# Vision tower with patch embedding, selective scan, attention and two MoE layers

A Trainium2 kernel in raw Bass, and a series of changes to it. Each change is traced through the code, then its result is given.

The tower runs five stages on one core: patch tokens, a selective-scan block, a mixture of experts, attention, and a second mixture of experts that stores the output. Each engine has its own program inside an `nc.Block()`, and counted semaphores order the engines against one another. The layer norm ahead of the scan, of attention and of each MoE passes between PE, DVE and ACT through banks 0 to 3 of `PS`, in two token halves. In the MoE stages PE computes router scores in `bank(7)` and each expert's first product in banks 0 to 3, ACT applies the gelu and the exponentials, Pool forms low-order parts of weights and hidden values, and DVE works out the gates. Expert weights stream in through two slots, the first two experts being unrolled as an opening ahead of a loop.

## The inputs

The reference program's inputs, by name, type and shape:

~~~text
x: float32 [16, 3, 96, 96]
L0_tok_ln1_g: float32 [768]
L0_tok_ln1_b: float32 [768]
L0_tok_W_lin: float32 [768, 192]
L0_tok_b_lin: float32 [192]
L0_tok_ln2_g: float32 [192]
L0_tok_ln2_b: float32 [192]
L0_tok_pos_embedding: float32 [1, 37, 192]
L0_tok_cls_token: float32 [1, 1, 192]
L0_attn_W_in: float32 [192, 768]
L0_attn_W_x: float32 [384, 128]
L0_attn_W_dt: float32 [384, 384]
L0_attn_b_dt: float32 [384]
L0_attn_A_log: float32 [64]
L0_attn_D: float32 [384]
L0_attn_W_out: float32 [384, 192]
L0_ffn_gate_weight: float32 [8, 192]
L0_ffn_w1: float32 [8, 192, 768]
L0_ffn_b1: float32 [8, 768]
L0_ffn_w2: float32 [8, 768, 192]
L0_ffn_b2: float32 [8, 192]
L1_attn_w_qkv: float32 [192, 576]
L1_attn_w_out: float32 [192, 192]
L1_attn_b_out: float32 [192]
L1_attn_ln_g: float32 [192]
L1_attn_ln_b: float32 [192]
L1_ffn_Wg: float32 [192, 8]
L1_ffn_W1: float32 [8, 192, 384]
L1_ffn_b1: float32 [8, 384]
L1_ffn_W2: float32 [8, 384, 192]
L1_ffn_b2: float32 [8, 192]
~~~

## The kernel

This version passes the check below. Parts that the changes do not touch are left out, as marked.

~~~python
from contextlib import ExitStack
import concourse.bass as bass
from concourse import mybir
ALU = mybir.AluOpType
ACT = mybir.ActivationFunctionType
F32 = mybir.dt.float32
FR = mybir.dt.float32r
BF16 = mybir.dt.bfloat16
I32 = mybir.dt.int32
AX_X = mybir.AxisListType.X
B, CH, IMG, PATCH = 16, 3, 96, 16
G = IMG // PATCH
N = G * G
T = N + 1
TOK = B * T
D = 192
P = 96
K = D // P
PD = CH * PATCH * PATCH
DI = 2 * D
KI = DI // P
NS = 64
E = 8
NH, HD = 12, 16
HG = 4
NG = NH // HG
EPS = 1e-5
BANK = 512
TT5 = 5
TPAD = TT5 * 128
HALVES = ((0, TOK // 2), (TOK // 2, TOK))
def halves(x):
    return x.rearrange("p (i f) -> p i f", i=2)
ROW_BLIN, ROW_LN2G, ROW_LN2B, ROW_BDT, ROW_D = 0, 2, 4, 6, 10
ROW_BOUT, ROW_LNG, ROW_LNB, ROW_GW, ROW_CLS, ROW_POS = 14, 16, 18, 20, 36, 38
NROWS = ROW_POS + 2 * T
H0, H1 = 768, 384
ROW_B0, ROW_B1 = 0, E * H0 // 128
NROWS_B = ROW_B1 + E * H1 // 128
# ... lines 40 to 42 left out
def layer_norm_pe(pe, s, x, sq, over, mean_ps, var_ps, pieces):
    for p, (a, b) in enumerate(pieces):
        for k in range(K):
            mm = pe.matmul(mean_ps[p][0:P, 0:b - a], over, x[:, k, a:b], start=(k == 0), stop=(k == K - 1))
        mm.then_inc(s["mean"], 1)
    for p, (a, b) in enumerate(pieces):
        pe.wait_ge(s["squared"], s["base"] + p + 1)
        for k in range(K):
            mm = pe.matmul(var_ps[p][0:P, 0:b - a], over, sq[:, k, a:b], start=(k == 0), stop=(k == K - 1))
        mm.then_inc(s["var"], 1)
def layer_norm_act(act, s, xc, sq, std, eps, var_ps, pieces):
    for p, (a, b) in enumerate(pieces):
        act.wait_ge(s["centred"], s["base"] + p + 1)
        act.activation(sq[:, :, a:b], xc[:, :, a:b], ACT.Square).then_inc(s["squared"], 1)
    for p, (a, b) in enumerate(pieces):
        act.wait_ge(s["var"], s["base"] + p + 1)
        act.activation(std[:, a:b], var_ps[p][0:P, 0:b - a], ACT.Sqrt, bias=eps).then_inc(s["std"], 1)
def layer_norm_dve(dve, s, x, xc, std, out, mean_ps, pieces):
    for p, (a, b) in enumerate(pieces):
        dve.wait_ge(s["mean"], s["base"] + p + 1)
        dve.tensor_tensor(xc[:, :, a:b], x[:, :, a:b],
                          mean_ps[p][0:P, 0:b - a].unsqueeze(1).to_broadcast([P, K, b - a]),
                          ALU.subtract).then_inc(s["centred"], 1)
    for p, (a, b) in enumerate(pieces):
        dve.wait_ge(s["std"], s["base"] + p + 1)
        dve.reciprocal(std[:, a:b], std[:, a:b]).then_inc(s["rstd"], 1)
        dve.wait_ge(s["rstd"], s["base"] + p + 1)
        dve.tensor_tensor(out[:, :, a:b], xc[:, :, a:b],
                          std[:, a:b].unsqueeze(1).to_broadcast([P, K, b - a]),
                          ALU.mult).then_inc(s["out"], 1)
def build_tower(nc, A, out):
    with ExitStack() as whole:
        def sem(name):
            return whole.enter_context(nc.semaphore(name))
        def sb_in(ctx, tag=""):
            return lambda name, shape, dt=F32: ctx.enter_context(nc.sbuf_tensor(tag + name, shape, dt))
        sb = sb_in(whole)
        PS = whole.enter_context(nc.psum_tensor("PS", [128, 8 * BANK], F32))
        def bank(i, n=1):
            return PS[:, i * BANK:(i + n) * BANK]
# ... lines 83 to 88 left out
        eps = sb("eps", [128, 1])
        V = sb("V", [P, NROWS])
        VB = sb("VB", [128, NROWS_B])
        xn = sb("xn", [P, K, TPAD])
        xc = sb("xc", [P, K, TOK])
        sq = sb("sq", [P, K, TOK])
        std = sb("std", [P, TOK])
        norm = layer_norm_sems(sem)
        build_tokens(nc, A, sem, sb_in, bank, locals())
        build_scan_block(nc, A, sem, sb_in, bank, locals())
        build_moe(nc, A, sem, sb_in, bank, locals(), layer=0)
        build_attention(nc, A, sem, sb_in, bank, locals())
        build_moe(nc, A, sem, sb_in, bank, locals(), layer=1, out=out)
def build_tokens(nc, A, sem, sb_in, bank, g):
    h, ident, over, ones, eps, V, VB = (g[n] for n in ("h", "ident", "over", "ones", "eps", "V", "VB"))
    xc, sq, std = (g[n] for n in ("xc", "sq", "std"))
    NP = B * N
    pieces = ((0, NP // 2), (NP // 2, NP))
    with ExitStack() as ctx:
        sb = sb_in(ctx)
        img = sb("img", [B * G, CH, PATCH, G, PATCH])
        normed = sb("normed", [B * G, G, CH * PATCH, PATCH])
# ... lines 111 to 141 left out
        L = dict(g["norm"], base=LN2)
        x_v = A["x"].rearrange("b c (g p) w -> b g c (p w)", g=G)
        with nc.Block() as block:
            @block.sync
            def _(sp):
                for c in range(CH):
                    sp.dma_start(img[:, c, :, :, :].rearrange("q p n w -> q (p n w)"), x_v[:, :, c, :]).then_inc(s_img[c], 16)
            @block.gpsimd
            def _(pool):
                pool.memset(ident[:, :], 0.0).then_inc(s_const, 1)
                pool.memset(ones[:, :], 1.0).then_inc(s_const, 1)
                pool.memset(over[:, :], 1.0 / D).then_inc(s_const, 1)
                pool.memset(eps[:, :], EPS).then_inc(s_const, 1)
                pool.wait_ge(s_const, 4)
                pool.affine_select(out=ident[:, :], in_=ident[:, :], compare_op=ALU.not_equal, fill=1.0,
                                   base=0, pattern=[[-1, 128]], channel_multiplier=1).then_inc(s_ident, 1)
            @block.scalar
            def _(act):
# ... lines 160 to 196 left out
                layer_norm_act(act, L, xc, sq, std, eps[0:P, :], [bank(2), bank(3)], pieces)
                act.wait_ge(L["out"], L["base"] + 2)
                for k in range(K):
                    act.activation(y0[:, k, :], y1[:, k, :], ACT.Identity,
# ... lines 201 to 265 left out
def build_scan_block(nc, A, sem, sb_in, bank, g):
# ... lines 267 to 269 left out
    GRP = P // 4
    COLS = GRP * T
    STEPS = DI // 2 // GRP
    ROWS = 2 * 3 * KI
    bc_d = nc.dram_tensor("bc_rows", [B, ROWS, P, T], BF16).ap()
    with ExitStack() as ctx:
# ... lines 276 to 286 left out
        with ExitStack() as ctx2:
# ... lines 288 to 322 left out
            L = dict(g["norm"], base=LN_SCAN)
            with nc.Block() as block:
                @block.sync
                def _(sp):
                    sp.dma_start(w_in[:, :, :], A["L0_attn_W_in"].rearrange("(k p) d -> p k d", p=P)).then_inc(s_w, 16)
                    sp.dma_start(w_dt[:, :, :], A["L0_attn_W_dt"].rearrange("(k p) d -> p k d", p=P)).then_inc(s_w, 16)
                    wx = A["L0_attn_W_x"].rearrange("(k p) d -> p k d", p=P)
                    for u in range(2):
                        sp.dma_start(w_b[:, :, u, :], wx[:, :, 0:NS]).then_inc(s_w, 16)
                        sp.dma_start(w_c[:, :, u, :], wx[:, :, NS:2 * NS]).then_inc(s_w, 16)
                        sp.dma_start(a_neg[u * NS:(u + 1) * NS, :],
                                     A["L0_attn_A_log"].rearrange("(n a) -> n a", a=1)).then_inc(s_al, 16)
                    sp.dma_start(w_out[:, :, :], A["L0_attn_W_out"].rearrange("(k p) d -> p k d", p=P)).then_inc(s_wout, 16)
                @block.gpsimd
                def _(pool):
                    pool.memset(c_diag[:, :, :], 0.0).then_inc(s_cz, 1)
                    pool.memset(sel[:, :, :, :], 0.0).then_inc(s_selz, 1)
                    pool.wait_ge(s_selz, 1)
                    n = 0
                    for part in range(3):
                        for half in range(2):
                            sv = sel[:, :, :, half * NS:(half + 1) * NS]
                            pool.affine_select(out=sv, in_=sv, compare_op=ALU.not_equal, fill=1.0,
                                               base=-(part * KI + 2 * half), pattern=[[-3 * KI, 2], [-1, 2], [0, NS]],
                                               channel_multiplier=1).then_inc(s_sel, 1)
                            n += 1
                            pool.wait_ge(s_sel, n)
                    for m in range(KI):
                        pool.wait_ge(s_lo, m + 1)
                        pool.tensor_tensor(dt[:, m, :], e[:, m, :], dt[:, m, :], ALU.subtract).then_inc(s_cor, 1)
                    for m in range(KI):
                        pool.wait_ge(s_hi, KI + m + 1)
                        pool.tensor_tensor(res[1][:, m, :], dtx[:, m, :], parts[:, 1, 0, m, :], ALU.subtract).then_inc(s_r1, 1)
                    for m in range(KI):
                        pool.wait_ge(s_mid, KI + m + 1)
                        pool.tensor_tensor(parts[:, 1, 2, m, :], res[1][:, m, :], parts[:, 1, 1, m, :], ALU.subtract)
                @block.tensor
                def _(pe):
                    layer_norm_pe(pe, L, h, sq, over[:, :], [bank(0), bank(1)], [bank(2), bank(3)], HALVES)
                    pe.wait_ge(s_w, 6 * 16)
                    def project(grp, lhs, rhs, kk, width):
                        if grp >= 4:
                            if grp - 4 <= 8:
                                pe.wait_ge(s_evd, grp - 3)
                            else:
                                pe.wait_ge(s_eva, grp - 12)
                        for p, (a, b) in enumerate(HALVES):
                            for k in range(kk):
                                mm = pe.matmul(bank(2 * (grp % 4) + p)[0:width, 0:b - a], lhs[:, k, :], rhs[:, k, a:b], start=(k == 0), stop=(k == kk - 1))
                        mm.then_inc(s_pj, 1)
                    pe.wait_ge(L["std"], L["base"] + 2)
                    for p, (a, b) in enumerate(HALVES):
                        pe.wait_ge(L["out"], L["base"] + p + 1)
                        for m in range(KI):
                            for k in range(K):
                                mm = pe.matmul(bank(2 * m + p)[0:P, 0:b - a], w_in[:, k, m * P:(m + 1) * P], xn[:, k, a:b],
                                               start=(k == 0), stop=(k == K - 1))
                            if p:
                                mm.then_inc(s_pj, 1)
                    pe.wait_ge(s_evd, KI)
                    for m in range(KI):
                        project(KI + m, w_dt[:, :, m * P:(m + 1) * P], xp, KI, P)
                    project(8, w_b[:, :, :, :].rearrange("p k u n -> p k (u n)"), xp, KI, 128)
                    project(9, w_c[:, :, :, :].rearrange("p k u n -> p k (u n)"), xp, KI, 128)
                    for m in range(KI):
                        project(10 + m, w_in[:, :, DI + m * P:DI + (m + 1) * P], xn, K, P)
                @block.scalar
                def _(act):
                    layer_norm_act(act, L, xc, sq, std, eps[0:P, :], [bank(2), bank(3)], HALVES)
                    act.wait_ge(s_al, 32)
                    act.activation(a_neg[:, :], a_neg[:, :], ACT.Exp).then_inc(s_ae, 1)
                    act.wait_ge(s_ae, 1)
                    act.mul(a_neg[:, :], a_neg[:, :], -1.0).then_inc(s_a, 1)
                    for m in range(KI):
                        act.wait_ge(s_abs, m + 1)
                        act.activation(e[:, m, :], e[:, m, :], ACT.Exp).then_inc(s_exp, 1)
                    for m in range(KI):
                        act.wait_ge(s_exp, m + 1)
                        act.activation(l[:, m, :], e[:, m, :], ACT.Ln, bias=1.0).then_inc(s_ln, 1)
                    act.wait_ge(s_cz, 1)
                    act.wait_ge(s_pj, 10)
                    act.copy(halves(Cs[:, :]), pair(2)).then_inc(s_eva, 1)
                    for w in range(2):
                        for m in range(KI):
                            act.wait_ge(s_z0 if w == 0 else s_dtx, m + 1)
                            act.copy(parts[:, w, 0, m, :], (dt, dtx)[w][:, m, :]).then_inc(s_hi, 1)
                    for w in range(2):
                        for m in range(KI):
                            act.wait_ge(s_low if w == 0 else s_r1, m + 1)
                            act.copy(parts[:, w, 1, m, :], res[w][:, m, :]).then_inc(s_mid, 1)
                    for m in range(KI):
                        act.wait_ge(s_pj, 11 + m)
                        act.activation(halves(silu[:, m, :]), pair(2 * ((10 + m) % 4))[0:P], ACT.Silu).then_inc(s_eva, 1)
# ... lines 416 to 478 left out
        PST = STEPS - 1
        LEAD = 2
        share = [T * s // STEPS for s in range(STEPS + 1)]
        Y_STEP = 2
# ... lines 483 to 498 left out
        with nc.Block() as block:
            @block.sync
            def _(sp):
                def store(b, slot):
                    sp.dma_start(bc_d[bass.ds(b, 1)].rearrange("a r p t -> p (a r) t"),
                                 parts[:, :, :, :, bass.ds(b * T, T)].rearrange("p w i k t -> p (w i k) t")
                                 ).then_inc(s_wr[slot], 16)
                def load(b, slot):
                    sp.dma_start(rows[:, slot, :], bc_d[bass.ds(b, 1)].rearrange("a r p t -> (a r) (p t)")
                                 ).then_inc(s_rd[slot], 16)
                store(0, 0)
                store(1, 1)
                for b in range(2):
                    sp.wait_ge(s_wr[b], 16)
                    load(b, b)
                    store(b + 2, b)
                with sp.Fori(1, B // 2 - 1) as i:
                    for slot in range(2):
                        sp.wait_ge(s_pdt, STEPS * (2 * i + slot - 1))
                        sp.wait_ge(s_wr[slot], 16 * (i + 1))
                        load(2 * i + slot, slot)
                        store(2 * i + slot + 2, slot)
                for b in range(B - 2, B):
                    sp.wait_ge(s_wr[b % 2], 16 * (b // 2 + 1))
                    sp.wait_ge(s_pdt, STEPS * (b - 1))
                    load(b, b % 2)
            @block.tensor
            def _(pe):
# ... lines 527 to 552 left out
                def project_out(p, images_done):
# ... lines 554 to 559 left out
                    mm.then_inc(s_po, 1)
                def image(b, turn, slot, last=False):
                    first = isinstance(b, int) and b == 0
                    older = not (isinstance(b, int) and b < 2)
# ... lines 564 to 591 left out
            def _(act):
# ... lines 593 to 605 left out
                def copy_x(b, c):
# ... lines 607 to 611 left out
                    else:
                        wait_count(act, s_u, PST * (b - 1) + (c + 5 if c < 3 else c + 1))
                    act.copy(xs[:, c % 4, :], x_ps).then_inc(s_xs, 1)
                def image(b, turn, slot, last=False):
                    for c in range(STEPS):
                        act.wait_ge(s_pdt, STEPS * b + c + 1)
                        d = decay_ps(c).rearrange("p (f t) -> p f t", t=T)[:, :, 1:T]
                        act.activation(d, d, ACT.Exp, scale=a_neg[:, 0:1]).then_inc(s_da, 1)
                        if c == Y_STEP - 1 and not (isinstance(b, int) and b < 2):
                            copy_y(b - 2, slot)
# ... lines 622 to 635 left out
            def _(pool):
                def image(b, turn, slot, last=False):
                    pool.wait_ge(s_bb, b + 1)
                    for c in range(PST):
                        pool.wait_ge(s_xs, PST * b + c + 1)
                        wait_count(pool, s_sc, STEPS * b + c - 3)
                        pool.tensor_tensor(u_[:, c % 4, :].rearrange("p (f t) -> p f t", t=T),
                                           xs[:, c % 4, :].rearrange("p (f t) -> p f t", t=T),
                                           bb[:, slot, :].unsqueeze(1).to_broadcast([128, GRP, T]),
                                           ALU.mult).then_inc(s_u, 1)
                images(pool, image)
            @block.vector
            def _(dve):
                def take_y(b, slot):
# ... lines 650 to 655 left out
                    dve.tensor_tensor(o, o, z, ALU.mult).then_inc(s_gy, 1)
                def image(b, turn, slot, last=False):
                    older = not (isinstance(b, int) and b < 2)
                    for c in range(STEPS):
# ... lines 660 to 687 left out
def build_attention(nc, A, sem, sb_in, bank, g):
# ... lines 689 to 691 left out
    STEPS = B // 2
    TQ = 64
    with ExitStack() as ctx:
# ... lines 695 to 728 left out
        L = dict(g["norm"], base=LN_ATT)
# ... lines 730 to 734 left out
        with nc.Block() as block:
            @block.sync
            def _(sp):
                sp.wait_ge(s_z, 2)
                wqkv = A["L1_attn_w_qkv"].rearrange("(k p) (w h d) -> p w k h d", p=P, w=3, h=NH)
                for w in range(2):
                    for k in range(K):
                        sp.dma_start(wq[:, w, k, :, 0:HD], wqkv[:, w, k, :, :]).then_inc(s_w, 16)
                sp.dma_start(wv[:, :, :], A["L1_attn_w_qkv"].rearrange("(k p) d -> p k d", p=P)[:, :, 2 * D:3 * D]).then_inc(s_w, 16)
                wo_v = A["L1_attn_w_out"].rearrange("(g j i) d -> j i g d", g=NG, j=HG)
                for j in range(HG):
                    sp.dma_start(wo[32 * j:32 * j + HD, :, :], wo_v[j]).then_inc(s_w, 16)
            @block.gpsimd
            def _(pool):
                pool.memset(wq[:, :, :, :, :], 0.0).then_inc(s_z, 1)
                pool.memset(wo[:, :, :], 0.0).then_inc(s_z, 1)
                pool.memset(keys[:, :, :, :, :], 0.0).then_inc(s_z, 1)
                pool.memset(q[:, :, :, T:TQ], 0.0).then_inc(s_z, 1)
                pool.memset(v[:, :, :, HD:32], 0.0).then_inc(s_z, 1)
            @block.tensor
            def _(pe):
                def scores(r):
                    if r >= 1:
                        pe.wait_ge(s_sub, 2 * r)
                    for c in range(NG):
                        mm = pe.matmul(bank(c)[:, 0:HG * 2 * T],
                                       q[:, c, 2 * r:2 * r + 2, :].rearrange("p b t -> p (b t)"),
                                       keys[:, c, r, :, :].rearrange("p j t -> p (j t)"), start=True, stop=True)
                    mm.then_inc(s_s, 1)
                layer_norm_pe(pe, L, h, sq, over[:, :], [bank(0), bank(1)], [bank(2), bank(3)], HALVES)
                pe.wait_ge(s_w, 9 * 16)
                pe.wait_ge(s_z, 5)
                pe.wait_ge(L["std"], L["base"] + 2)
                for p, (a, b) in enumerate(HALVES):
                    pe.wait_ge(L["out"], L["base"] + p + 1)
                    for c in range(NG):
                        for k in range(K):
                            mm = pe.matmul(bank(2 * c + p)[:, 0:b - a],
                                           wq[:, 0, k, HG * c:HG * c + HG, :].rearrange("p h d -> p (h d)"),
                                           xn[:, k, a:b], start=(k == 0), stop=(k == K - 1))
                        if p:
                            mm.then_inc(s_qk, 1)
                for w in range(1, 2):
                    for c in range(NG):
                        n = w * NG + c
                        if n >= 4:
                            pe.wait_ge(s_qke, n - 3)
                        if n - 4 >= NG:
                            pe.wait_ge(s_kd, n - 4 - NG + 1)
                        for p, (a, b) in enumerate(HALVES):
                            for k in range(K):
                                mm = pe.matmul(bank(2 * (n % 4) + p)[:, 0:b - a],
                                               wq[:, w, k, HG * c:HG * c + HG, :].rearrange("p h d -> p (h d)"),
                                               xn[:, k, a:b], start=(k == 0), stop=(k == K - 1))
                        mm.then_inc(s_qk, 1)
                pe.wait_ge(s_qke, 2 * NG)
                pe.wait_ge(s_kd, NG)
                scores(0)
                for b in range(B):
# ... lines 794 to 835 left out
            def _(act):
                layer_norm_act(act, L, xc, sq, std, eps[0:P, :], [bank(2), bank(3)], HALVES)
                for n in range(2 * NG):
                    act.wait_ge(s_qk, n + 1)
                    if n < NG:
                        act.copy(q[:, n, :, 0:T].rearrange("p (i b) t -> p i b t", i=2),
                                 pair(2 * (n % 4)).rearrange("p i (b t) -> p i b t", t=T)).then_inc(s_qke, 1)
                    else:
                        if n == NG:
                            act.wait_ge(s_z, 5)
                        for j in range(2):
                            cp = act.copy(own_keys(n - NG, j), key_bank(n, j))
                        cp.then_inc(s_qke, 1)
                def exp(r):
                    act.wait_ge(s_sub, 2 * (r + 1))
                    act.activation(pr[:, r % 2, :], pr[:, r % 2, :], ACT.Exp, scale=HD ** -0.5).then_inc(s_exp, 1)
                def copy_probs(r):
                    act.wait_ge(s_pt, r + 1)
                    if r >= 2:
                        act.wait_ge(s_o, r - 1)
                    act.copy(pT[:, r % 2, :, :].rearrange("p n q -> p (n q)"), bank(4, 3)[0:T, :]).then_inc(s_pe, 1)
                def copy_heads(r):
                    act.wait_ge(s_o, r + 1)
                    act.copy(oT[:, :, 2 * r * T:2 * (r + 1) * T],
                             bank(7)[:, 0:2 * NG * T].rearrange("p (c q) -> p c q", c=NG)).then_inc(s_oe, 1)
                exp(0)
                for r in range(STEPS):
                    if r == 0:
                        exp(1)
                    copy_probs(r)
                    copy_heads(r)
                    if r + 2 < STEPS:
                        exp(r + 2)
                for m in range(K):
                    for p, (a, b) in enumerate(HALVES):
                        act.wait_ge(s_y, 2 * m + p + 1)
                        act.activation(y[:, m, a:b], bank(4 + 2 * m + p)[0:P, 0:b - a], ACT.Identity,
                                       bias=V[:, ROW_BOUT + m:ROW_BOUT + m + 1]).then_inc(s_ye, 1)
                layer_norm_act(act, L2, xc, sq, std, eps[0:P, :], [bank(2), bank(3)], HALVES)
                act.wait_ge(L2["out"], L2["base"] + 2)
                for k in range(K):
                    act.activation(y[:, k, :], y[:, k, :], ACT.Identity, bias=V[:, ROW_LNB + k:ROW_LNB + k + 1],
                                   scale=V[:, ROW_LNG + k:ROW_LNG + k + 1]).then_inc(s_af, 1)
            @block.vector
            def _(dve):
                layer_norm_dve(dve, L, h, xc, std, xn, [bank(0), bank(1)], HALVES)
                def shift(r):
                    for u in range(2):
# ... lines 884 to 891 left out
                        if r >= 2:
                            dve.wait_ge(s_pt, r - 1)
                        dve.tensor_tensor(pv, sv, mv.unsqueeze(3).to_broadcast([TQ, NG, HG, T]), ALU.subtract).then_inc(s_sub, 1)
                def normalise(r):
                    s = r % 2
# ... lines 897 to 901 left out
                    dve.wait_ge(s_rc, r + 1)
                    dve.tensor_tensor(pn, pn, sm[:, s, :].unsqueeze(2).to_broadcast([128, NH, T]), ALU.mult).then_inc(s_pr, 1)
                for c in range(NG):
                    dve.wait_ge(s_z, 5)
                    dve.wait_ge(s_qk, NG + c + 1)
                    for j in range(2, HG):
                        cp = dve.tensor_copy(own_keys(c, j), key_bank(NG + c, j))
# ... lines 909 to 923 left out
def build_moe(nc, A, sem, sb_in, bank, g, layer, out=None):
# ... lines 925 to 928 left out
    H = (H0, H1)[layer]
    MC = H // 128
# ... lines 931 to 934 left out
    CAP = 2 * TOK
    LAST = TOK - 4 * 128
    NB2 = 3
    with ExitStack() as ctx:
# ... lines 939 to 946 left out
        PASSES = ((0, 0), (0, 1), (1, 0))
# ... lines 948 to 980 left out
        L = dict(g["norm"], base=(LN_MOE0, LN_MOE1)[layer])
        WAYS, ROUNDS = 8, 10
        if layer == 0:
            s_ct = sem(f"{tag}_counted")
            s_tt = sem(f"{tag}_total")
            s_sT = sem(f"{tag}_scores_ready")
            s_sTp = sem(f"{tag}_scores_transposed")
            s_oi = sem(f"{tag}_offset_in")
            s_of = sem(f"{tag}_offset")
            tri = sb("tri", [E, E])
            scT = sb("scT", [E, TPAD])
            eq = sb("eq", [E, TOK])
            pre = sb("pre", [E, TOK])
            ones_r = sb("ones_r", [E, TOK])
            cnt = sb("cnt", [128, WAYS], BF16)
            ones_b = sb("ones_b", [128, 128], BF16)
            thr = sb("thr", [128, 1])
            cand = sb("cand", [128, WAYS], I32)
            sel = sb("sel", [128, WAYS])
            digit = sb("digit", [128, WAYS])
            digits = sb("digits", [128, ROUNDS, WAYS], I32)
            above = sb("above", [128, WAYS, TT5 * E])
            need = sb("need", [128, 1])
            lim = sb("lim", [E, 1])
        else:
            w_g = sb("w_g", [P, K, E])
            s_wg = sem("w_g_loaded")
# ... lines 1008 to 1014 left out
        with nc.Block() as block:
            @block.sync
            def _(sp):
                def load1(e, s):
                    sp.dma_start(w1[s][:, :, :], W1[bass.ds(e, 1)].rearrange("a (k p) d -> p (a k) d", p=P)).then_inc(s_w1[s], 16)
                def load2(e, s):
                    sp.dma_start(w2[s][:, :, :], W2[bass.ds(e, 1)].rearrange("a (m p) d -> p (a m) d", p=128)).then_inc(s_w2[s], 16)
                if layer == 1:
                    sp.dma_start(w_g[:, :, :], A["L1_ffn_Wg"].rearrange("(k p) e -> p k e", p=P)).then_inc(s_wg, 16)
                sp.dma_start(b2[:, :], b2_d).then_inc(s_b2, 16)
                for s in range(2):
                    load1(s, s)
                    load2(s, s)
                for s in range(2):
                    sp.wait_ge(s_sp1, s + 1)
                    load1(s + 2, s)
                with sp.Fori(1, E // 2 - 1) as i:
                    for s in range(2):
                        sp.wait_ge(s_sp2, 2 * i + s - 1)
                        load2(2 * i + s, s)
                        sp.wait_ge(s_sp1, 2 * i + s + 1)
                        load1(2 * i + s + 2, s)
                for e in range(E - 2, E):
                    sp.wait_ge(s_sp2, e - 1)
                    load2(e, e % 2)
                if layer == 1:
                    ov = out.rearrange("b t d -> (b t) d")
                    sp.wait_ge(s_fin, TT5 + TT5)
                    sp.dma_start(ov[0:512].rearrange("(i p) d -> p i d", p=128), fin[:, 0:4, :]).then_inc(s_o, 16)
                    sp.dma_start(ov[512:TOK], fin[0:LAST, 4, :]).then_inc(s_o, 16)
                    sp.wait_ge(s_o, 32)
            @block.gpsimd
            def _(pool):
                pool.memset(xn[:, :, TOK:TPAD], 0.0).then_inc(s_pad, 1)
                pool.memset(valid[:, 0:1], 1.0).then_inc(s_pad, 1)
                pool.memset(valid[:, 1:2], 0.0).then_inc(s_pad, 1)
                pool.memset(acc[:, TT5 - 1, :], 0.0).then_inc(s_pad, 1)
                pool.wait_ge(s_pad, 4)
                for c, fill in ((0, 0.0), (1, -1.0)):
                    pool.affine_select(out=valid[:, c:c + 1], in_=valid[:, c:c + 1], compare_op=ALU.is_ge, fill=fill,
                                       base=LAST - 1, pattern=[[0, 1]], channel_multiplier=-1).then_inc(s_pad, 1)
                if layer == 0:
                    for j in range(WAYS):
                        pool.memset(digit[:, j:j + 1], float(j)).then_inc(s_pad, 1)
                    pool.memset(scT[:, :], 0.0).then_inc(s_pad, 1)
                    pool.memset(ones_r[:, :], 1.0).then_inc(s_pad, 1)
                    pool.memset(ones_b[:, :], 1.0).then_inc(s_pad, 1)
                    pool.memset(cnt[:, :], 0.0).then_inc(s_pad, 1)
                    pool.memset(gT[:, :], 0.0).then_inc(s_pad, 1)
                    pool.affine_select(out=tri[:, :], in_=ones[0:E, 0:E], compare_op=ALU.is_ge, fill=0.0,
                                       base=-1, pattern=[[1, E]], channel_multiplier=-1).then_inc(s_pad, 1)
                else:
                    for e in range(E):
                        pool.memset(em[:, :, e:e + 1], float(e - E)).then_inc(s_pad, 1)
                for n, (w, wp, s_l, s_done) in enumerate(((w1, w1_p, s_w1, s_sp1), (w2, w2_p, s_w2, s_sp2))):
                    for s in range(2):
                        pool.wait_ge(s_l[s], 16)
                        pool.wait_ge(s_whi, 2 * n + s + 1)
                        pool.tensor_tensor(wp[s][1][:, :, :], w[s][:, :, :], wp[s][0][:, :, :].bitcast(F32),
                                           ALU.subtract).then_inc(s_done, 1)
                def expert(e, s, opening=False):
                    for m in range(MC):
                        if m == 0 and not opening:
                            pool.wait_ge(s_m2, NB2 * (e - 1))
                        pool.wait_ge(s_hhi, MC * e + m + 1)
                        pool.tensor_tensor(hid_p[s][1][:, m, :], hid[(s * MC + m) % 2][:, :],
                                           hid_p[s][0][:, m, :].bitcast(F32), ALU.subtract).then_inc(s_hlo, 1)
                expert(0, 0, opening=True)
                expert(1, 1, opening=True)
                with pool.Fori(1, E // 2) as i:
                    for s in range(2):
                        expert(2 * i + s, s)
            n_pad = 12 + WAYS if layer == 0 else 6 + E
            @block.tensor
            def _(pe):
                layer_norm_pe(pe, L, h, sq, over[:, :], [bank(0), bank(1)], [bank(2), bank(3)], HALVES)
                pe.wait_ge(L["out"], L["base"] + 2)
                pe.wait_ge(s_pad, n_pad)
                wg = w_g if layer == 1 else V[:, ROW_GW:ROW_GW + K * E].rearrange("p (e k) -> p k e", k=K)
                def logits():
                    if layer == 1:
                        pe.wait_ge(s_wg, 16)
                    for i in range(TT5):
                        for k in range(K):
                            mm = pe.matmul(bank(7)[:, i * E:(i + 1) * E], xn[:, k, i * 128:(i + 1) * 128], wg[:, k, :],
                                           start=(k == 0), stop=(k == K - 1))
                    mm.then_inc(s_lg, 1)
                if layer == 0:
                    logits()
                def total(n):
                    pe.wait_ge(s_ct, n + 1)
                    pe.matmul(bank(7)[:, 64:64 + WAYS], ones_b[:, :], cnt[:, :], start=True, stop=True).then_inc(s_tt, 1)
                def product1(e, s, turn, opening=False, between=None):
                    pe.wait_ge(s_sp1, e + 1)
                    for m in range(MC):
                        if not (opening and e == 0 and m < 2):
                            pe.wait_ge(s_hid, MC * e + m - 1)
                        for p, (a, b) in enumerate(HALVES):
                            n = 0
                            for k in range(K):
                                for wi, xi in PASSES:
                                    mm = pe.matmul(bank(2 * ((s * MC + m) % 2) + p)[:, 0:b - a],
                                                   w1_p[s][wi][:, k, m * 128:(m + 1) * 128], xn_p[xi][:, k, a:b],
                                                   start=(n == 0), stop=(n == 3 * K - 1))
                                    n += 1
                        mm.then_inc(s_m1, 1)
                        if between:
                            between()
                def product2(e, s, turn, opening=False, between=None):
                    pe.wait_ge(s_sp2, e + 1)
                    pe.wait_ge(s_hlo, MC * (e + 1))
# ... lines 1126 to 1146 left out
                def offset():
                    pe.wait_ge(s_oi, 1)
                    pe.matmul(bank(7)[0:E, 80:81], tri[:, :], pre[:, TOK - 1:TOK], start=True, stop=True).then_inc(s_of, 1)
                def turn_gates():
                    pe.wait_ge(s_g, 1)
# ... lines 1152 to 1155 left out
                if layer == 0:
                    steps = [None, None, turn_scores] + [lambda n=n: total(n) for n in range(ROUNDS + 1)] + [offset, turn_gates]
                    def one_step():
                        step = steps.pop(0) if steps else None
                        if step:
                            step()
                    product1(0, 0, 0, opening=True, between=one_step)
                    product1(1, 1, 0, between=one_step)
                    product2(0, 0, 0, opening=True, between=one_step)
                    assert not steps
                else:
                    product1(0, 0, 0, opening=True)
                    logits()
                    product1(1, 1, 0)
                    pe.wait_ge(s_gd, 1)
                    for i in range(TT5):
                        t = pe.transpose(bank(5, 2)[0:E, i * 128:(i + 1) * 128], gate[:, i, :], ident[:, :])
                    t.then_inc(s_gp, 1)
                    pe.wait_ge(s_g, 1)
                    product2(0, 0, 0, opening=True)
                product1(2, 0, 1)
                product2(1, 1, 0)
# ... lines 1178 to 1204 left out
            def _(act):
                layer_norm_act(act, L, xc, sq, std, eps[0:P, :], [bank(2), bank(3)], HALVES)
                for w, wp, s_l in ((w1, w1_p, s_w1), (w2, w2_p, s_w2)):
                    for s in range(2):
                        act.wait_ge(s_l[s], 16)
                        act.copy(wp[s][0][:, :, :], w[s][:, :, :]).then_inc(s_whi, 1)
                act.wait_ge(L["out"], L["base"] + 2)
                for k in range(K):
                    act.copy(xn_p[0][:, k, :], xn[:, k, 0:TOK]).then_inc(s_xhi, 1)
                if layer == 0:
                    act.wait_ge(s_ei, 1)
                    act.activation(ex[:, :, :], sc[:, :, :], ACT.Exp).then_inc(s_ex, 1)
                act.wait_ge(s_pad, n_pad)
                def expert(e, s, opening=False):
                    for m in range(MC):
                        q = (s * MC + m) % 2
                        act.wait_ge(s_m1, MC * e + m + 1)
                        if not (opening and e == 0 and m < 2):
                            act.wait_ge(s_hlo, MC * e + m - 1)
                        act.activation(hid[q][:, :].rearrange("p (i f) -> p i f", i=2),
                                       bank(2 * q, 2).rearrange("p (i f) -> p i f", i=2)[:, :, 0:TOK // 2], gelu,
                                       bias=VB[:, bass.ds(row_b1 + MC * e + m, 1)]).then_inc(s_hid, 1)
                        if m == 0 and not opening:
                            act.wait_ge(s_m2, NB2 * (e - 1))
                        act.wait_ge(s_hid, MC * e + m + 1)
                        act.copy(hid_p[s][0][:, m, :], hid[q][:, :]).then_inc(s_hhi, 1)
                expert(0, 0, opening=True)
                expert(1, 1, opening=True)
                if layer == 1:
                    act.wait_ge(s_ei, 1)
                    act.activation(pr[1][:, :], m1[:, :], ACT.Exp).then_inc(s_ex, 1)
                with act.Fori(1, E // 2) as i:
                    for s in range(2):
                        expert(2 * i + s, s)
            @block.vector
            def _(dve):
                layer_norm_dve(dve, L, h, xc, std, xn, [bank(0), bank(1)], HALVES)
                chain = [0]
                def link(ins):
                    chain[0] += 1
# ... lines 1245 to 1248 left out
                for k in range(K):
                    dve.wait_ge(s_xhi, k + 1)
                    dve.tensor_tensor(xn_p[1][:, k, :], xn[:, k, 0:TOK], xn_p[0][:, k, :].bitcast(F32),
                                      ALU.subtract).then_inc(s_xlo, 1)
                dve.wait_ge(s_pad, n_pad)
                if layer == 0:
                    for n in range(ROUNDS):
                        link(dve.tensor_scalar(digits[:, n, :], digit[:, :], float(1 << 3 * (ROUNDS - 1 - n)), None, ALU.mult))
                dve.wait_ge(s_lg, 1)
                lg = bank(7)[:, 0:TT5 * E].rearrange("p (i e) -> p i e", e=E)
                if layer == 0:
                    link(dve.tensor_reduce(m1[:, :], lg, AX_X, ALU.max))
                    dve.tensor_tensor(sc[:, :, :], lg, over_e(m1[:, :]), ALU.subtract).then_inc(s_ei, 1)
                    dve.wait_ge(s_ex, 1)
                    link(dve.tensor_reduce(m1[:, :], ex[:, :, :], AX_X, ALU.add))
                    link(dve.reciprocal(m1[:, :], m1[:, :]))
# ... lines 1265 to 1269 left out
                    for n in range(ROUNDS):
# ... lines 1271 to 1274 left out
                        with nc.allow_low_precision(reason="counts up to 40, summed in float32 and exact in bfloat16"):
                            dve.tensor_reduce(cnt[:, :], above[:, :, :], AX_X, ALU.add).then_inc(s_ct, 1)
                        if n == 0:
                            dve.wait_ge(s_sTp, 1)
                            link(dve.tensor_copy(scT[:, 0:TOK], bank(5, 2)[0:E, 0:TOK]))
                        dve.wait_ge(s_tt, n + 1)
                        link(dve.scalar_tensor_tensor(sel[:, :], bank(7)[:, 64:64 + WAYS], float(CAP), c_f, ALU.is_ge, ALU.mult))
                        link(dve.tensor_reduce(thr[:, :], sel[:, :], AX_X, ALU.max))
# ... lines 1283 to 1286 left out
                    with nc.allow_low_precision(reason="counts up to 40, summed in float32 and exact in bfloat16"):
                        dve.tensor_reduce(cnt[:, 0:1], above[:, 0, :], AX_X, ALU.add).then_inc(s_ct, 1)
                    dve.wait_ge(s_tt, ROUNDS + 1)
                    link(dve.tensor_scalar(need[:, :], bank(7)[:, 64:65], -1.0, float(CAP), ALU.mult, ALU.add))
                    link(dve.tensor_scalar(eq[:, :], scT[:, 0:TOK], thr[0:E, :], None, ALU.is_equal))
# ... lines 1292 to 1299 left out
                else:
                    link(dve.tensor_copy(sc[:, :, :], lg))
                    for n in range(2):
# ... lines 1303 to 1307 left out
                        if n == 0:
                            link(dve.scalar_tensor_tensor(sc[:, :, :], oh[0][:, :, :], -3e38, sc[:, :, :], ALU.mult, ALU.add))
                    dve.tensor_tensor(m1[:, :], top[1][:, :], top[0][:, :], ALU.subtract).then_inc(s_ei, 1)
                    dve.wait_ge(s_ex, 1)
                    link(dve.tensor_scalar(pr[0][:, :], pr[1][:, :], 1.0, None, ALU.add))
                    link(dve.reciprocal(pr[0][:, :], pr[0][:, :]))
# ... lines 1314 to 1318 left out
                    dve.tensor_copy(gT[:, :], bank(5, 2)[0:E, 0:TPAD]).then_inc(s_g, 1)
                def accumulate(e, opening=False):
                    for j in range(NB2):
                        dve.wait_ge(s_m2, NB2 * e + j + 1)
# ... lines 1323 to 1367 left out
_INS = [
# ... lines 1369 to 1373 left out
def kernel(**inputs):
# ... lines 1375 to 1379 left out
    for name in _INS:
        a = _np.ascontiguousarray(inputs[name])
        arrays[f"in_{name}"] = a
        aps[name] = nc.dram_tensor(f"in_{name}", a.shape, mybir.dt.from_np(a.dtype), kind="ExternalInput").ap()
    shape = (B, T, D)
    out = nc.dram_tensor("out_tokens", shape, F32, kind="ExternalOutput").ap()
# ... lines 1386 to 1389 left out
~~~

## The check

Each version is built for the chip and then run in the instruction-level simulator with its race detector on. The run must end, and the outputs must be finite and agree with the reference within bounds. A version can fail by a data race (a PSUM bank conflict among them), a semaphore race, a deadlock, NaN or inf, wrong values, a read of memory that it has not written, or a refusal by the build. The simulator fills memory that was never written with NaN and refuses most reads of bytes that still belong to an earlier tile.

## Change 1, to the kernel above

~~~diff
--- before.py
+++ after.py
@@ -762,19 +762,10 @@
                                        keys[:, c, r, :, :].rearrange("p j t -> p (j t)"), start=True, stop=True)
                     mm.then_inc(s_s, 1)
                 layer_norm_pe(pe, L, h, sq, over[:, :], [bank(0), bank(1)], [bank(2), bank(3)], HALVES)
+                pe.wait_ge(L["out"], L["base"] + 2)
                 pe.wait_ge(s_w, 9 * 16)
                 pe.wait_ge(s_z, 5)
-                pe.wait_ge(L["std"], L["base"] + 2)
-                for p, (a, b) in enumerate(HALVES):
-                    pe.wait_ge(L["out"], L["base"] + p + 1)
-                    for c in range(NG):
-                        for k in range(K):
-                            mm = pe.matmul(bank(2 * c + p)[:, 0:b - a],
-                                           wq[:, 0, k, HG * c:HG * c + HG, :].rearrange("p h d -> p (h d)"),
-                                           xn[:, k, a:b], start=(k == 0), stop=(k == K - 1))
-                        if p:
-                            mm.then_inc(s_qk, 1)
-                for w in range(1, 2):
+                for w in range(2):
                     for c in range(NG):
                         n = w * NG + c
                         if n >= 4:
@@ -1099,8 +1090,7 @@
                             mm = pe.matmul(bank(7)[:, i * E:(i + 1) * E], xn[:, k, i * 128:(i + 1) * 128], wg[:, k, :],
                                            start=(k == 0), stop=(k == K - 1))
                     mm.then_inc(s_lg, 1)
-                if layer == 0:
-                    logits()
+                logits()
                 def total(n):
                     pe.wait_ge(s_ct, n + 1)
                     pe.matmul(bank(7)[:, 64:64 + WAYS], ones_b[:, :], cnt[:, :], start=True, stop=True).then_inc(s_tt, 1)
@@ -1165,7 +1155,6 @@
                     assert not steps
                 else:
                     product1(0, 0, 0, opening=True)
-                    logits()
                     product1(1, 1, 0)
                     pe.wait_ge(s_gd, 1)
                     for i in range(TT5):
@@ -1211,9 +1200,11 @@
                 act.wait_ge(L["out"], L["base"] + 2)
                 for k in range(K):
                     act.copy(xn_p[0][:, k, :], xn[:, k, 0:TOK]).then_inc(s_xhi, 1)
+                act.wait_ge(s_ei, 1)
                 if layer == 0:
-                    act.wait_ge(s_ei, 1)
                     act.activation(ex[:, :, :], sc[:, :, :], ACT.Exp).then_inc(s_ex, 1)
+                else:
+                    act.activation(pr[1][:, :], m1[:, :], ACT.Exp).then_inc(s_ex, 1)
                 act.wait_ge(s_pad, n_pad)
                 def expert(e, s, opening=False):
                     for m in range(MC):
@@ -1230,9 +1221,6 @@
                         act.copy(hid_p[s][0][:, m, :], hid[q][:, :]).then_inc(s_hhi, 1)
                 expert(0, 0, opening=True)
                 expert(1, 1, opening=True)
-                if layer == 1:
-                    act.wait_ge(s_ei, 1)
-                    act.activation(pr[1][:, :], m1[:, :], ACT.Exp).then_inc(s_ex, 1)
                 with act.Fori(1, E // 2) as i:
                     for s in range(2):
                         expert(2 * i + s, s)
~~~

In attention the q projection joins the k loop behind one wait on both halves of `xn`, and in the layer 1 MoE `logits()` and the `ACT.Exp` on `m1` move ahead of the experts. Two things are to be checked: whether every bank the joined loop overwrites has had its last reader, and whether `s_ei` reaches 1 without work that ACT does after waiting on it.

Group `n` of the joined loop writes `bank(2 * (n % 4) + p)`: groups 0 to 3 fill banks 0 to 7, and groups 4 and 5 return to banks 0 to 3. The layer norm reads banks 0 and 1 on DVE and banks 2 and 3 on ACT. Its semaphores chain `centred`, `squared`, `var`, `std`, `out`, so `pe.wait_ge(L["out"], L["base"] + 2)` stands behind both readers. Groups 4 and 5 wait for `s_qke` at 1 and 2, raised by ACT's copies of groups 0 and 1. `s_qk` still rises six times. Each overwritten bank has had its last reader.

Ahead of `s_ei`, the printed waits of DVE in layer 1 are for the layer norm, `s_xhi`, `s_pad` and `s_lg`. ACT issues its norm share and both `s_xhi` copies before `act.wait_ge(s_ei, 1)`. Pool raises `s_pad` to 6 + 8 = 14 before it waits for any weight. PE raises `s_lg` in its one `logits()` call, ahead of `product1`. None of these needs an expert, so `s_ei` reaches 1.

Verdict: it passes the check.

Result: the version passed the check.

## Change 2, to the kernel above

~~~diff
--- before.py
+++ after.py
@@ -1099,8 +1099,7 @@
                             mm = pe.matmul(bank(7)[:, i * E:(i + 1) * E], xn[:, k, i * 128:(i + 1) * 128], wg[:, k, :],
                                            start=(k == 0), stop=(k == K - 1))
                     mm.then_inc(s_lg, 1)
-                if layer == 0:
-                    logits()
+                logits()
                 def total(n):
                     pe.wait_ge(s_ct, n + 1)
                     pe.matmul(bank(7)[:, 64:64 + WAYS], ones_b[:, :], cnt[:, :], start=True, stop=True).then_inc(s_tt, 1)
@@ -1165,7 +1164,6 @@
                     assert not steps
                 else:
                     product1(0, 0, 0, opening=True)
-                    logits()
                     product1(1, 1, 0)
                     pe.wait_ge(s_gd, 1)
                     for i in range(TT5):
@@ -1211,9 +1209,11 @@
                 act.wait_ge(L["out"], L["base"] + 2)
                 for k in range(K):
                     act.copy(xn_p[0][:, k, :], xn[:, k, 0:TOK]).then_inc(s_xhi, 1)
+                act.wait_ge(s_ei, 1)
                 if layer == 0:
-                    act.wait_ge(s_ei, 1)
                     act.activation(ex[:, :, :], sc[:, :, :], ACT.Exp).then_inc(s_ex, 1)
+                else:
+                    act.activation(pr[1][:, :], m1[:, :], ACT.Exp).then_inc(s_ex, 1)
                 act.wait_ge(s_pad, n_pad)
                 def expert(e, s, opening=False):
                     for m in range(MC):
@@ -1230,9 +1230,6 @@
                         act.copy(hid_p[s][0][:, m, :], hid[q][:, :]).then_inc(s_hhi, 1)
                 expert(0, 0, opening=True)
                 expert(1, 1, opening=True)
-                if layer == 1:
-                    act.wait_ge(s_ei, 1)
-                    act.activation(pr[1][:, :], m1[:, :], ACT.Exp).then_inc(s_ex, 1)
                 with act.Fori(1, E // 2) as i:
                     for s in range(2):
                         expert(2 * i + s, s)
~~~

In the layer 1 MoE, `logits()` moves ahead of `product1(0, 0, 0, opening=True)`, and ACT's `s_ei` wait and `ACT.Exp` move ahead of the opening experts. Two things are to be checked: whether DVE can raise `s_ei` without any result of ACT's experts, and whether `m1` and `pr[1]` stay free of conflicting accesses while ACT uses them.

DVE raises `s_ei` in layer 1 on the subtraction into `m1`. The waits printed before it are the layer norm's, `s_xhi`, `s_pad` and `s_lg`. ACT issues its norm work and the two `s_xhi` copies ahead of `act.wait_ge(s_ei, 1)`. Pool's 6 + 8 = 14 increments of `s_pad` precede its waits for weights. `logits()` is called once in each layer, before `product1`, and in layer 1 adds only a wait for `s_wg`, the first DMA that SP issues. No expert stands in this chain. The scores also stay intact in `bank(7)`, since `product1` writes banks 0 to 3.

`m1` is written by the instruction that carries `then_inc(s_ei, 1)`, and DVE's next line is `dve.wait_ge(s_ex, 1)`. Between these two, ACT's `Exp` reads `m1`, writes `pr[1]` and raises `s_ex`. DVE's `tensor_scalar` reads `pr[1]` after that wait. The `Exp` behind the opening experts is deleted, so ACT writes `pr[1]` once and no second write can meet DVE's reads.

Verdict: it passes the check.

Result: the version passed the check.

## Change 3, on top of change 1

~~~diff
--- before.py
+++ after.py
@@ -1090,7 +1090,8 @@
                             mm = pe.matmul(bank(7)[:, i * E:(i + 1) * E], xn[:, k, i * 128:(i + 1) * 128], wg[:, k, :],
                                            start=(k == 0), stop=(k == K - 1))
                     mm.then_inc(s_lg, 1)
-                logits()
+                if layer == 0:
+                    logits()
                 def total(n):
                     pe.wait_ge(s_ct, n + 1)
                     pe.matmul(bank(7)[:, 64:64 + WAYS], ones_b[:, :], cnt[:, :], start=True, stop=True).then_inc(s_tt, 1)
@@ -1155,6 +1156,7 @@
                     assert not steps
                 else:
                     product1(0, 0, 0, opening=True)
+                    logits()
                     product1(1, 1, 0)
                     pe.wait_ge(s_gd, 1)
                     for i in range(TT5):
@@ -1200,11 +1202,9 @@
                 act.wait_ge(L["out"], L["base"] + 2)
                 for k in range(K):
                     act.copy(xn_p[0][:, k, :], xn[:, k, 0:TOK]).then_inc(s_xhi, 1)
-                act.wait_ge(s_ei, 1)
                 if layer == 0:
+                    act.wait_ge(s_ei, 1)
                     act.activation(ex[:, :, :], sc[:, :, :], ACT.Exp).then_inc(s_ex, 1)
-                else:
-                    act.activation(pr[1][:, :], m1[:, :], ACT.Exp).then_inc(s_ex, 1)
                 act.wait_ge(s_pad, n_pad)
                 def expert(e, s, opening=False):
                     for m in range(MC):
@@ -1221,6 +1221,9 @@
                         act.copy(hid_p[s][0][:, m, :], hid[q][:, :]).then_inc(s_hhi, 1)
                 expert(0, 0, opening=True)
                 expert(1, 1, opening=True)
+                if layer == 1:
+                    act.wait_ge(s_ei, 1)
+                    act.activation(pr[1][:, :], m1[:, :], ACT.Exp).then_inc(s_ex, 1)
                 with act.Fori(1, E // 2) as i:
                     for s in range(2):
                         expert(2 * i + s, s)
~~~

In layer 1, `logits()` moves to between the opening `product1` calls, and ACT's `s_ei` wait and `ACT.Exp` move after the two opening experts. Two things are to be checked: whether ACT's opening experts depend on nothing that DVE does after its wait on `s_ex`, and whether `s_lg` is raised exactly once per layer, ahead of PE's wait on `s_gd`.

ACT's `expert` waits for `s_m1` from PE, `s_hlo` from Pool and its own `s_hid`; `opening=True` skips the wait for `s_m2`. PE's two `product1` calls wait for `s_sp1`, raised by Pool's weight split, and for `s_hid`. Pool's `expert` waits for ACT's `s_hhi`. With `MC` = 3, none of the six columns of experts 0 and 1 needs anything that DVE does behind `dve.wait_ge(s_ex, 1)`. ACT therefore reaches its `Exp` and raises `s_ex` before the loop, where the first wait for `s_m2` stands.

`logits()` is called once under `layer == 0` and once in the `else` branch, so `s_lg` is 1 in each layer, as `dve.wait_ge(s_lg, 1)` asks. In layer 1 PE reaches it after column 2 of `product1(0, 0, 0, opening=True)`, which waits for `s_hid` at 1; ACT raises that with no `s_ei` wait in front. The call precedes `pe.wait_ge(s_gd, 1)`, and `product1(1, 1, 0)` writes banks 0 to 3, so the scores in `bank(7)` survive until DVE copies them.

Verdict: it passes the check.

Result: the version passed the check.
